# A change to a kernel

A Trainium2 kernel in raw Bass. Each change is traced through the code before it is run; then its result is given, and at the end why.

## The inputs

The reference program's inputs, by name, type and shape:

~~~text
x: float32 [32, 256, 128]
adj: float32 [32, 256, 256]
L0_gnn_w_se: float32 [3, 128]
L0_gnn_b_se: float32 [3]
L0_gnn_conv1_w: float32 [128, 128, 1]
L0_gnn_bn1_g: float32 [128]
L0_gnn_bn1_b: float32 [128]
L0_gnn_bn1_m: float32 [128]
L0_gnn_bn1_v: float32 [128]
L0_gnn_conv2_w: float32 [128, 128, 17]
L0_gnn_bn2_g: float32 [128]
L0_gnn_bn2_b: float32 [128]
L0_gnn_bn2_m: float32 [128]
L0_gnn_bn2_v: float32 [128]
L0_gnn_w_msg: float32 [128, 128]
L0_gnn_b_msg: float32 [128]
L0_gnn_w_ih: float32 [384, 256]
L0_gnn_b_ih: float32 [384]
L0_gnn_w_hh: float32 [384, 128]
L0_gnn_b_hh: float32 [384]
L0_ffn_gate_w: float32 [128, 16]
L0_ffn_gate_b: float32 [16]
L0_ffn_w1: float32 [16, 128, 256]
L0_ffn_w2: float32 [16, 128, 256]
L0_ffn_w3: float32 [16, 256, 128]
L1_gnn_W_t: float32 [128, 128]
L1_gnn_b_t: float32 [128]
L1_gnn_W_h: float32 [128, 128]
L1_gnn_theta: float32 [128, 128]
L1_ffn_gate_w: float32 [128, 8]
L1_ffn_gate_b: float32 [8]
L1_ffn_w1: float32 [8, 128, 512]
L1_ffn_b1: float32 [8, 512]
L1_ffn_w2: float32 [8, 512, 128]
L1_ffn_b2: float32 [8, 128]
L2_gnn_W_rel: float32 [128, 128]
L2_gnn_b_rel: float32 [128]
L2_gnn_W_root: float32 [128, 128]
L2_gnn_ln_gamma: float32 [128]
L2_gnn_ln_beta: float32 [128]
L2_ffn_W_fx: float32 [512, 128]
L2_ffn_b_fx: float32 [512]
L2_ffn_W_x: float32 [512, 128]
L2_ffn_b_x: float32 [512]
L2_ffn_W_slice: float32 [64, 64]
L2_ffn_b_slice: float32 [64]
L2_ffn_temperature: float32 [1, 8, 1, 1]
L2_ffn_hy_in_w: float32 [1168, 512]
L2_ffn_hy_conv_w: float32 [640, 3]
L2_ffn_hy_conv_b: float32 [640]
L2_ffn_hy_dt_bias: float32 [8]
L2_ffn_hy_A_log: float32 [8]
L2_ffn_hy_D: float32 [8]
L2_ffn_hy_fcD_w: float32 [8, 512]
L2_ffn_hy_norm_w: float32 [512]
L2_ffn_hy_out_w: float32 [512, 512]
L2_ffn_out_w: float32 [128, 512]
L2_ffn_out_b: float32 [128]
L3_gnn_Wq: float32 [128, 128]
L3_gnn_Wk: float32 [128, 128]
L3_gnn_Wv: float32 [128, 128]
L3_gnn_Wo: float32 [128, 128]
L3_gnn_bo: float32 [128]
L3_ffn_ln1_w: float32 [128]
L3_ffn_ln2_w: float32 [128]
L3_ffn_wq: float32 [128, 128]
L3_ffn_wk: float32 [64, 128]
L3_ffn_wv: float32 [64, 128]
L3_ffn_wo: float32 [128, 128]
L3_ffn_router_w: float32 [8, 128]
L3_ffn_w1: float32 [8, 341, 128]
L3_ffn_w2: float32 [8, 128, 341]
L3_ffn_w3: float32 [8, 341, 128]
~~~

## The kernel

This version passes the check below. Parts that the changes do not touch are left out, as marked.

~~~python
from contextlib import ExitStack
import numpy as np
import concourse.bass as bass
from concourse import mybir
F32 = mybir.dt.float32
F32R = mybir.dt.float32r
I32 = mybir.dt.int32
U32 = mybir.dt.uint32
ALU = mybir.AluOpType
ACT = mybir.ActivationFunctionType
AX = mybir.AxisListType
ds = bass.ds
P = 128
D = 128
GRAPHS, NODES = 32, 256
TILES = GRAPHS * NODES // P
TURN = 512
TT = TURN // P
TURNS = GRAPHS * NODES // TURN
EPS = 1e-5
RMS_EPS = 1e-6
def every_turn(eng, body, count=TURNS):
    body(0, 0, True, False)
    body(1, 1, False, False)
    with eng.Fori(2, count - 3, 2) as t:
        body(t, 0, False, False)
        body(t + 1, 1, False, False)
    body(count - 2, 0, False, False)
    body(count - 1, 1, False, True)
# ... lines 30 to 33 left out
class Layout:
    def __init__(self, **fields):
        self.at, self.cols = {}, 0
        for name, (rows, cols) in fields.items():
            self.at[name] = (self.cols, rows, cols)
            self.cols += cols
    def view(self, region, name):
        c, rows, cols = self.at[name]
# ... lines 42 to 44 left out
        for name, (c, rows, cols) in self.at.items():
# ... lines 46 to 48 left out
LAYOUT["gnn0"] = Layout(
    conv1=(P, D), conv2=(P, CONV_TAPS * D), w_se=(P, 3), b_se=(3, 1), bn=(P, 8),
    w_msg=(P, D), b_msg=(P, D), w_ih=(P, 6 * D), w_hh=(P, 3 * D), b_ih=(P, 3), b_hh=(P, 3))
SPARE = {"ffn2": 24 * P}
# ... lines 53 to 59 stand in the diff
        def _(sp):
# ... lines 61 to 78 stand in the diff
    then(v, v.tensor_scalar(part[:].bitcast(U32), c.var_eps[:].bitcast(U32), 1, None, ALU.logical_shift_right), sem, 1)
    then(v, v.tensor_scalar(y[:].bitcast(U32), part[:].bitcast(U32), -1.0, float(0x5F3759DF), ALU.mult, ALU.add), sem, 2)
    n = 2
    for _ in range(4):
        then(v, v.scalar_tensor_tensor(part[:], y[:], -0.5, y[:], ALU.mult, ALU.mult), sem, n + 1)
        then(v, v.tensor_tensor(part[:], part[:], c.var_eps[:], ALU.mult), sem, n + 2)
        then(v, v.scalar_tensor_tensor(y[:], part[:], 1.5, y[:], ALU.add, ALU.mult), sem, n + 3)
        n += 3
def normalise(v, c, turn, h):
    for k in range(TT):
        t = turn * TT + k
        ins = v.tensor_scalar(h[:, k, :], c.src[:, t, :], c.rstd[:, ds(t, 1)], c.shift[:, ds(t, 1)],
                              ALU.mult, ALU.add)
    return ins
def finish_rows(v, c, turn, store=True):
# ... lines 94 to 100 stand in the diff
    v.tensor_tensor(c.MV[:, :, 1], even[:, :, 2], odd[:, :, 2], ALU.add)
    then(v, v.tensor_tensor(c.between[:], even[:, :, 1], odd[:, :, 1], ALU.subtract), sem, 1)
    v.tensor_scalar(c.MV[:, :, 0], c.MV[:, :, 0], 0.5, None, ALU.mult)
    then(v, v.scalar_tensor_tensor(c.between[:], c.between[:], 0.25, c.between[:], ALU.mult, ALU.mult), sem, 2)
    then(v, v.scalar_tensor_tensor(c.MV[:, :, 1], c.MV[:, :, 1], 1.0 / n, c.between[:], ALU.mult, ALU.add), sem, 3)
def hold(v, c, cell=1):
    v.tensor_copy(c.tick[:, cell:cell + 1], c.tick[:, 0:1])
def mean_square(v, out, mv, sem, turn, done):
    then(v, v.tensor_tensor(out[:], mv[:, :, 0], mv[:, :, 0], ALU.mult), sem, turn + 1)
    v.scalar_tensor_tensor(out[:], out[:], RMS_EPS, mv[:, :, 1], ALU.add, ALU.add).then_inc(done, 1)
def wait_past(eng, sem, value):
    if not isinstance(value, int) or value > 0:
        eng.wait_ge(sem, value)
def counted(eng, value):
    return value if isinstance(value, int) else eng.to_reg(value)
def tiles4(ap):
    return ap.rearrange("p (k d) -> p k d", k=TT)
def phase_gnn0(nc, c):
# ... lines 119 to 122 left out
    w_hh = w["w_hh"].rearrange("p (g o) -> p g o", g=3)
    SEG = NODES + 2 * CONV_PAD
    with ExitStack() as ctx:
        def sb(name, shape):
            return ctx.enter_context(nc.sbuf_tensor("g0_" + name, shape, F32))
        def sem(name):
            return c.sem("g0_" + name)
        h = sb("h", [P, TT, D])
        hT = [sb(f"hT{i}", [P, TURN]) for i in range(2)]
        def sbr(name, shape):
            return ctx.enter_context(nc.sbuf_tensor("g0_" + name, shape, F32R))
# ... lines 134 to 139 left out
        sT, sqT = of_n[0:3, :], of_n[32:35, :]
# ... lines 141 to 147 left out
        B = c.bank
        consts = sem("consts"); consts_pow = sem("consts_pow"); vlink0 = sem("vlink0")
        h_ready = sem("h_ready")
# ... lines 151 to 153 left out
        s_ps, s_ready, s2_ready = sem("s_ps"), sem("s_ready"), sem("s2_ready")
# ... lines 155 to 159 left out
        ghn_ps, r_ps, z_ps, n_ps = sem("ghn_ps"), sem("r_ps"), sem("z_ps"), sem("n_ps")
        r_ready, z_ready, npre_ready, n_ready = sem("r_ready"), sem("z_ready"), sem("npre_ready"), sem("n_ready")
# ... lines 162 to 167 stand in the diff
                def load(t, par, first, last):
                    if not first and not (isinstance(t, int) and t == 1):
                        sp.wait_ge(A_ready, t - 1)
                    sp.dma_start(adj[par][:], c.adjT[t]).then_inc(adj_ready[par], 16)
                every_turn(sp, load)
            @block.gpsimd
# ... lines 174 to 179 stand in the diff
                v.memset(c1[:], 0.0).then_inc(vlink0, 1)
# ... lines 181 to 200 left out
                v.tensor_tensor(bnc[:, 4:6], bn[:, :, 2], bnc[:, 6:8], ALU.mult).then_inc(vlink0, 1)
# ... lines 202 to 213 stand in the diff
                    v.tensor_tensor(cpad_lo[:, :, CONV_PAD:CONV_PAD + NODES], c1[:],
                                    cpad_hi[:, :, CONV_PAD:CONV_PAD + NODES], ALU.subtract).then_inc(c1_lo_ready, 1)
                    v.wait_ge(s_ready, t + 1)
                    v.tensor_scalar(of_m[0:3, :], sT, 2.0, None, ALU.mult)
                    v.tensor_tensor(of_m[64:67, :], sT, sT, ALU.mult).then_inc(s2_ready, 1)
                    v.wait_ge(msg_ps, t + 1)
                    if not first:
                        v.wait_ge(nmp_ps, t)
# ... lines 222 to 237 stand in the diff
                    v.wait_ge(c2_ps, t + 1)
# ... lines 239 to 244 stand in the diff
                    v.wait_ge(n_ps, t + 1)
# ... lines 246 to 250 left out
                    v.scalar_tensor_tensor(outT[:], B[6][:], 1.0, outT[:], ALU.add, ALU.mult).then_inc(z_part, 1)
# ... lines 252 to 258 stand in the diff
                    a.wait_ge(hT_ps, t + 1)
                    a.activation(hT[par][:], B[0][:], ACT.Copy).then_inc(hT_ready, 1)
                a.wait_ge(consts, 2)
                evac_hT(0, 0)
                def turn(t, par, first, last):
# ... lines 264 to 267 left out
                    for g in range(2):
                        ins = a.activation(cpad_hi[:, g, CONV_PAD:CONV_PAD + NODES], B[1][:, g * NODES:(g + 1) * NODES],
                                           ACT.Relu, bias=shift1, scale=scale1)
                    ins.then_inc(c1_hi_ready, 1)
                    for g in range(2):
                        ins = a.activation(c1[:, g, :], B[1][:, g * NODES:(g + 1) * NODES],
# ... lines 274 to 291 stand in the diff
                    a.activation(B[6][:], B[6][:], ACT.Tanh, bias=rz_half[:, 1:2], scale=0.5).then_inc(z_ready, 1)
# ... lines 293 to 298 stand in the diff
                def to_features(t):
                    pe.wait_ge(h_ready, t + 1)
# ... lines 301 to 309 left out
                def turn(t, par, first, last):
                    hTp = hT[par]
                    pe.wait_ge(hT_ready, t + 1)
# ... lines 313 to 325 stand in the diff
                        pe.wait_ge(taps_split, 1)
                    def taps(weights, rows, a, b):
                        for k in range(a, b):
                            ins = mm(B[1][:].rearrange("p (g n) -> p g n", g=2), weights[:, k, :], rows[:, :, k:k + NODES],
                                     start=(weights is taps_hi and rows is cpad_hi and k == 0),
                                     stop=(rows is cpad_lo and k == CONV_TAPS - 1))
                        return ins
                    taps(taps_hi, cpad_hi, 0, CONV_TAPS)
# ... lines 334 to 339 stand in the diff
                        ins = mm(B[5 + g][:, (k % 2) * NODES:(k % 2 + 1) * NODES], of_m[:, k * P:(k + 1) * P],
# ... lines 341 to 348 stand in the diff
                        to_features(t + 1)
# ... lines 350 to 362 left out
                    for gate, done in ((0, r_ps), (2, n_ps), (1, z_ps)):
# ... lines 364 to 369 stand in the diff
        self.eps, self.capacity = eps, capacity
        self.chunks = -(-hidden // P)
        self.tiles = top * TILES + count
# ... lines 373 to 376 left out
MOE = {
    "ffn0": Experts(16, 256, 2, True),
# ... lines 379 to 384 stand in the diff
REGION = TOKENS + P
NOWHERE = float(1 << 22)
def moe_fields(m):
    return {"gate_w": (P, m.count), "w1": (P, m.count * m.width), "w3": (P, m.count * m.chunks * D),
            "order": (P, m.count), "base": (P, m.count), "tile_row": (P, 2), "token": (P, TILES), "spare": (P, m.tiles)}
LAYOUT["ffn0"] = Layout(gate_b=(P, 16), **moe_fields(MOE["ffn0"]))
LAYOUT["ffn1"] = Layout(gate_b=(P, 8), b1=(P, 8 * 512), b2=(P, 8 * D), **moe_fields(MOE["ffn1"]))
LAYOUT["ffn3"] = Layout(ln2=(P, 1), **moe_fields(MOE["ffn3"]))
# ... lines 393 to 405 stand in the diff
    r.gate = [sb(f"gate{k}", [P, TILES]) for k in range(m.top)]
    r.used = sb("used", [P, m.count])
    r.ones, r.upto = sb("ones", [P, P]), sb("upto", [P, P])
    r.experts, r.offsets = sb("experts", [1, m.tiles // 4], I32), sb("offsets", [1, m.tiles], I32)
# ... lines 410 to 420 stand in the diff
            return ctx.enter_context(nc.sbuf_tensor(f"{name}_r_{n}", shape, dt))
        def sem(n):
            return c.sem(f"{name}_r_{n}")
        self.mean, self.spread, self.between, self.var, self.rstd, self.shift = (
            sb(n, [P, TT]) for n in "mean spread between var rstd shift".split())
# ... lines 426 to 434 left out
        (self.zeroed, self.filled, self.upto_ready, self.merged, self.squared, self.joined, self.rms, self.var_ready,
# ... lines 436 to 438 left out
         self.masked, self.in_rank, self.kept, self.places_ready, self.slots_ready) = (sem(n) for n in (
# ... lines 440 to 444 left out
        (self.best_ready, self.is_best, self.weighed, self.first_ready, self.hot_ready, self.taken_out, self.picked,
         self.place_ready) = ([sem(f"{n}{k}") for k in range(m.top)] for n in (
             "best_ready is_best weighed first_ready hot_ready taken_out picked place_ready").split())
        self.scattered = [c.dma_sem[name, "dispatched", i] for i in range(2)]
# ... lines 449 to 455 left out
    def vector_begin(self, v):
# ... lines 457 to 464 left out
        v.memset(self.r.pad[:, D:D + 1], NOWHERE).then_inc(self.zeroed, 1)
# ... lines 466 to 471 stand in the diff
        v.wait_ge(self.merged, now)
        v.tensor_scalar(self.mean[:], self.mean[:], 0.5, None, ALU.mult)
        v.scalar_tensor_tensor(self.between[:], self.between[:], 0.25, self.between[:], ALU.mult, ALU.mult).then_inc(self.squared, 1)
        v.wait_ge(self.squared, now)
        v.scalar_tensor_tensor(self.spread[:], self.spread[:], 1.0 / D, self.between[:], ALU.mult, ALU.add).then_inc(self.joined, 1)
        v.wait_ge(self.joined, now)
        if "ln2" in self.w:
            v.tensor_tensor(self.between[:], self.mean[:], self.mean[:], ALU.mult).then_inc(self.rms, 1)
            v.wait_ge(self.rms, now)
# ... lines 481 to 503 stand in the diff
# ... lines 504 to 518 left out
        for k in range(m.top):
# ... lines 520 to 523 left out
            v.tensor_tensor(self.eq[:], self.eq[:], self.experts_(w["order"]), ALU.mult).then_inc(self.weighed[k], 1)
# ... lines 525 to 527 left out
            v.tensor_tensor(self.hot[k][:], self.experts_(w["order"]), self.tiles_(self.key), ALU.is_equal).then_inc(self.hot_ready[k], 1)
# ... lines 529 to 549 left out
    def vector_places(self, v, t, par, now):
        m, w, r = self.m, self.w, self.r
        v.tensor_reduce(self.by_expert[:], self.chosen[:].rearrange("p k e -> p e k"), AX.X, ALU.add).then_inc(self.counted, 1)
        v.wait_ge(self.counted, now)
# ... lines 554 to 556 left out
        if m.capacity:
# ... lines 558 to 561 left out
            v.tensor_scalar(self.key[:], self.key[:], float(m.capacity), None, ALU.is_le).then_inc(self.kept, 1)
            v.wait_ge(self.kept, now)
            v.tensor_tensor(r.gate[0][:, ds(t * TT, TT)], self.best[0][:], self.key[:], ALU.mult)
        v.tensor_tensor(self.places[:], rank, self.experts_(w["base"]), ALU.add).then_inc(self.places_ready, 1)
        v.wait_ge(self.places_ready, now)
# ... lines 567 to 572 left out
    def pool_begin(self, g):
        r = self.r
        g.memset(r.ones[:], 1.0)
        g.memset(r.upto[:], 1.0).then_inc(self.filled, 1)
        g.wait_ge(self.filled, 1)
        g.affine_select(out=r.upto[:], in_=r.upto[:], compare_op=ALU.is_ge, fill=0.0, base=0,
# ... lines 579 to 592 stand in the diff
                                     self.h[k][par][:, j, :], None).then_inc(self.scattered[par], 16)
# ... lines 594 to 599 stand in the diff
            a.activation(self.h[1][par][:, :, 0:D], self.h[0][par][:, :, 0:D], ACT.Copy).then_inc(self.second_ready, 1)
    def scalar_hT(self, a, t):
        a.wait_ge(self.hT_ps, t + 1)
        wait_past(a, self.logits_ps, t)
        if "ln2" in self.w:
            a.activation(self.hT[:], self.rows_bank[:], ACT.Copy, scale=self.w["ln2"]).then_inc(self.hT_ready, 1)
        else:
            a.activation(self.hT[:], self.rows_bank[:], ACT.Copy).then_inc(self.hT_ready, 1)
    def scalar_exp(self, a, t):
        a.wait_ge(self.shifted, t + 1)
        a.activation(self.probs[:], self.logits[:], ACT.Exp).then_inc(self.exp_ready, 1)
# ... lines 611 to 616 stand in the diff
    def tensor_logits(self, pe, t):
        E = self.m.count
        pe.wait_ge(self.hT_ready, t + 1)
        wait_past(pe, self.places_ready, t)
        for k in range(TT):
            ins = pe.matmul(self.small[:, k * E:(k + 1) * E], self.hT[:, k * P:(k + 1) * P], self.w["gate_w"], start=True, stop=True)
        ins.then_inc(self.logits_ps, 1)
    def tensor_rank(self, pe, t):
        E, r = self.m.count, self.r
        pe.wait_ge(self.upto_ready, 1)
        pe.wait_ge(self.chosen_ready if self.m.top > 1 else self.hot_ready[0], t + 1)
# ... lines 628 to 631 left out
                      start=False, stop=False, skip_group_check=True)
# ... lines 633 to 639 stand in the diff
                route.pool_begin(g)
                route.pool_rstd(g, 0)
                def turn(t, par, first, last):
                    if not last:
                        route.pool_rstd(g, t + 1)
                    route.pool_dispatch(g, t, par)
                every_turn(g, turn)
                route.pool_end(g)
            @block.vector
# ... lines 649 to 670 stand in the diff
                def turn(t, par, first, last):
                    route.tensor_hT(pe, t, par)
                    route.tensor_logits(pe, t)
                    route.tensor_rank(pe, t)
                every_turn(pe, turn)
def moe_table(nc, c, name, m, w, r):
    E, B = m.count, c.bank
    with ExitStack() as ctx:
        def sb(n, shape, dt=F32):
            return ctx.enter_context(nc.sbuf_tensor(f"{name}_t_{n}", shape, dt))
        def sem(n):
            return c.sem(f"{name}_t_{n}")
# ... lines 683 to 686 left out
        expert, number, first, limit, past, local = (sb(n, [P, 2]) for n in "expert number first limit past local".split())
# ... lines 688 to 696 left out
            def _(pe):
                pe.matmul(B[0][:, 0:E], r.ones[:], r.used[:], start=True, stop=True).then_inc(count_ps, 1)
                pe.wait_ge(spread_ready, 1)
                for k in range(4):
                    ins = pe.matmul(B[1][:, k * P:(k + 1) * P], r.ones[:], spread[:, k, :], start=True, stop=True)
                ins.then_inc(row_ps, 1)
            @block.sync
            def _(sp):
                sp.wait_ge(pads_ready, 1)
                for e in range(E):
                    at = sp.value_load(r.pad_at[0:1, e:e + 1], min_val=0, max_val=(E - 1) * REGION + TOKENS)
                    sp.dma_start(c.sorted_rows[ds(at, P), :], r.pad[:]).then_inc(r.padded, 16)
# ... lines 709 to 737 left out
                done(v.tensor_tensor(passed[:], both(w["order"]), wide(number[:]), ALU.is_equal))
# ... lines 739 to 753 left out
def moe_experts(nc, c, name, m, w, r):
    E, NCH, B = m.count, m.chunks, c.bank
    Q = 4
    QUADS = m.tiles // Q
# ... lines 758 to 761 left out
    with ExitStack() as ctx:
        def sb(n, shape, dt=F32):
            return ctx.enter_context(nc.sbuf_tensor(f"{name}_e_{n}", shape, dt))
        def sem(n):
            return c.sem(f"{name}_e_{n}")
        rows_in = [sb(f"rows_in{i}", [P, Q, ROW]) for i in range(2)]
# ... lines 768 to 778 left out
        gathered, scattered = ([c.dma_sem[name, n, i] for i in range(2)] for n in ("gathered", "scattered"))
# ... lines 780 to 789 left out
        with nc.Block() as block:
# ... lines 791 to 886 left out
            def _(pe):
# ... lines 888 to 925 left out
                def quad(q, par, first, last):
                    now = quad_experts(pe, q)
                    before = now if first else quad_experts(pe, q - 1)
# ... lines 929 to 937 left out
                before = quad_experts(pe, QUADS - 1)
# ... lines 939 to 942 left out
def moe_combine(nc, c, name, m, w, r):
    with ExitStack() as ctx:
        def sb(n, shape, dt=F32):
            return ctx.enter_context(nc.sbuf_tensor(f"{name}_c_{n}", shape, dt))
        def sem(n):
            return c.sem(f"{name}_c_{n}")
# ... lines 949 to 956 left out
            def _(sp):
                def load(t, par, first, last):
                    wait_past(sp, used, t - 1)
                    for k in range(m.top):
                        sp.dma_start(y[par][k][:], c.y_turns[k * TURNS + t]).then_inc(loaded[par], 16)
                every_turn(sp, load)
# ... lines 963 to 987 left out
            def _(a):
                def turn(t, par, first, last):
                    a.wait_ge(loaded[par], 8 * m.top * (t - par) + 16 * m.top)
                    for k in range(TT):
                        ins = a.activation(y[par][0][:, k, :], y[par][0][:, k, :], ACT.Copy, scale=r.gate[0][:, ds(t * TT + k, 1)])
                    ins.then_inc(weighted, 1)
                every_turn(a, turn)
LAYOUT["gnn1"] = Layout(theta=(P, D), w_t=(P, D), w_h=(P, D), b_t=(P, D))
def phase_gnn1(nc, c):
# ... lines 997 to 999 left out
    B = c.bank
    with ExitStack() as ctx:
        def sb(n, shape, dt=F32):
            return ctx.enter_context(nc.sbuf_tensor(f"g1_{n}", shape, dt))
        def sem(n):
            return c.sem(f"g1_{n}")
# ... lines 1006 to 1017 left out
        h_ready, hT_ps, hT_ready = sem("h_ready"), sem("hT_ps"), sem("hT_ready")
# ... lines 1019 to 1026 left out
            def _(sp):
                def load(t, par, first, last):
                    wait_past(sp, agg_ps, t - 1)
                    sp.dma_start(adj[par][:], c.adjT[t]).then_inc(adj_ready[par], 16)
                every_turn(sp, load)
# ... lines 1032 to 1037 left out
                def turn(t, par, first, last):
                    if not last:
                        degree_norm(t + 1, 1 - par)
# ... lines 1041 to 1146 left out
def phase_gnn2(nc, c):
# ... lines 1148 to 1150 left out
    B = c.bank
    def wide(ap):
        return ap[:, None, :].broadcast_to([P, TT, D])
    with ExitStack() as ctx:
        def sb(n, shape, dt=F32):
            return ctx.enter_context(nc.sbuf_tensor(f"g2_{n}", shape, dt))
        def sem(n):
            return c.sem(f"g2_{n}")
# ... lines 1159 to 1168 left out
        hn_ready, hg_ready, h_ready = sem("hn_ready"), sem("hg_ready"), sem("h_ready")
# ... lines 1170 to 1173 left out
            def _(sp):
                def load(t, par, first, last):
                    wait_past(sp, agg_ps, t - 1)
                    sp.dma_start(adj[par][:], c.adjT[t]).then_inc(adj_ready[par], 16)
                every_turn(sp, load)
# ... lines 1179 to 1188 left out
                def turn(t, par, first, last):
                    if not last:
                        front(t + 1, 1 - par)
# ... lines 1192 to 1223 left out
            def _(a):
                def turn(t, par, first, last):
                    a.wait_ge(hT_ps, t + 1)
                    a.activation(hT[par][:], B[0][:], ACT.Copy).then_inc(hT_ready, 1)
                    a.wait_ge(agg_ps, t + 1)
                    a.activation(aggT[:], B[1][:], ACT.Copy).then_inc(agg_ready, 1)
                every_turn(a, turn)
# ... lines 1231 to 1264 left out
def phase_ffn2(nc, c):
# ... lines 1266 to 1275 left out
    B = c.bank
    LG = (B[3], B[2])
# ... lines 1278 to 1281 left out
    with ExitStack() as ctx:
        def sb(n, shape, dt=F32):
            return ctx.enter_context(nc.sbuf_tensor(f"f2_{n}", shape, dt))
        def sem(n):
            return c.sem(f"f2_{n}")
# ... lines 1287 to 1308 left out
        ms, ve, rstd = sb("ms", [P, 1]), sb("ve", [P, 1]), sb("rstdy", [P, 1])
# ... lines 1310 to 1386 left out
                def residual(t):
                    v.wait_ge(fin_ps, t + 1)
                    then(v, v.tensor_tensor(c.xs[:], tiles4(B[4][:]), c.X[:, ds(t * TT, TT), :], ALU.add), x_sum, t + 1)
                    then(v, v.tensor_tensor(c.xs[:], c.xs[:], w["out_b"][:, None, :].broadcast_to([P, TT, D]), ALU.add), x_done, t + 1)
                    finish_rows(v, c, t)
# ... lines 1392 to 1754 left out
def phase_attention(nc, c, name):
# ... lines 1756 to 1758 left out
    B = c.bank
# ... lines 1760 to 1762 left out
    QUADS = U // 4
    SPAN = [(0, 128), (128, 256)] if causal else [(0, 256), (256, 256)]
    BLOCKS = [(0, 0, 0), (1, 0, 128), (1, 1, 256)] if causal else [(0, 0, 0), (1, 0, 128), (0, 1, 256), (1, 1, 384)]
    WIDTH = 384 if causal else 512
    SCORE_BANKS = [B[2], B[3], B[5]] if causal else [B[2], B[3], B[5], B[6]]
    PV_BANK = B[6] if causal else B[7]
# ... lines 1769 to 1787 left out
    with ExitStack() as ctx:
        def sb(n, shape, dt=F32):
            return ctx.enter_context(nc.sbuf_tensor(f"{name}_{n}", shape, dt))
        def sem(n):
            return c.sem(f"{name}_{n}")
# ... lines 1793 to 1825 left out
        with nc.Block() as block:
            @block.sync
            def _(sp):
                if not causal:
                    def load(t, par, first, last):
                        if not first:
                            wait_past(sp, low_ready, (t - 1) * U)
                        sp.dma_start(nla[par][:], c.adj[t]).then_inc(adj_ready[par], 16)
                    every_turn(sp, load)
# ... lines 1835 to 1848 left out
                def turn(t, par, first, last):
                    if not last:
                        front(t + 1, 1 - par)
# ... lines 1852 to 1967 left out
            def _(a):
# ... lines 1969 to 1989 left out
                def exp(t, par, u):
# ... lines 1991 to 1994 left out
                    bank = SCORE_BANKS[bank_of[u]]
                    for qt, (c0, keys) in enumerate(SPAN):
                        ins = a.activation(prob[u % 4][:, c0:c0 + keys], bank[:, c0:c0 + keys], ACT.Exp,
                                           bias=low[u % 4][:, qt:qt + 1], scale=-1.0,
# ... lines 1999 to 2056 left out
            def _(pe):
# ... lines 2058 to 2105 left out
                def turn_T(t, u):
# ... lines 2107 to 2109 left out
                    for qt, kt, col in BLOCKS:
                        src = SPAN[qt][0] + kt * P
                        ins = pe.transpose(B[4][:, col:col + P], prob[u % 4][:, src:src + P], c.ident[:])
                    ins.then_inc(pt_ps, 1)
                def product_v(t, par, quad):
# ... lines 2115 to 2120 left out
                    for kt in range(2):
                        for j in range(4):
# ... lines 2123 to 2126 left out
                            if causal and kt == 1:
                                dst, src = PV_BANK[32 * j:32 * j + 32, half + P:half + NODES], pT[:, 256:384]
                            else:
                                dst, src = out, pT[:, kt * 256:kt * 256 + 256]
# ... lines 2131 to 2209 left out
def program(nc, dram, order):
    with ExitStack() as ctx:
        c = Core()
        c.order, c.dram = order, dram
        c.adjT, c.adj = (dram[n].rearrange("(t k p) n -> t p k n", p=P, k=4) for n in ("adjT", "adj"))
        def sb(name, shape, dt=F32):
            return ctx.enter_context(nc.sbuf_tensor(name, shape, dt))
        c.sem = lambda name: ctx.enter_context(nc.semaphore(name))
        c.X = sb("X", [P, TILES, D])
        c.ST, c.MV, c.between = sb("ST", [P, TILES, 6]), sb("MV", [P, TILES, 2]), sb("between", [P, TILES])
        c.xs = sb("xs", [P, TT, D])
        c.tick = sb("tick", [P, 6])
        c.var_eps, c.rstd, c.shift, c.minus_half = (sb(n, [P, TILES]) for n in ("var_eps", "rstd", "shift", "minus_half"))
# ... lines 2223 to 2226 left out
        c.block = {n: arena[:, 0:cols[k]] if k % 2 == 0 else arena[:, size - cols[k]:size] for k, n in enumerate(order)}
# ... lines 2228 to 2232 left out
        c.bank = [ctx.enter_context(nc.psum_tensor(f"bank{i}", [P, 512], F32)) for i in range(8)]
        c.dma_sem = {(name, n, i): c.sem(f"{name}_{n}{i}") for name in MOE for n in ("dispatched", "gathered", "scattered", "padded") for i in range(1 if n == "padded" else 2)}
        c.w_ready = {n: c.sem("w_ready_" + n) for n in order}
# ... lines 2236 to 2243 left out
        with nc.Block() as block:
            @block.sync
            def _(sp):
                sp.dma_start(c.block[order[0]], dram[order[0]]).then_inc(c.w_ready[order[0]], 16)
                for k in range(4):
                    sp.dma_start(c.X[:, 16 * k:16 * k + 16, :], x_tiles[:, 16 * k:16 * k + 16, :]).then_inc(x_in[k], 16)
            @block.gpsimd
            def _(g):
                g.memset(c.minus_half[:], -0.5)
                g.memset(c.tick[:], 0.0)
                g.memset(c.ident[:], 0.0).then_inc(zeroed, 1)
                g.wait_ge(zeroed, 1)
                g.affine_select(out=c.ident[:], in_=c.ident[:], compare_op=ALU.not_equal, fill=1.0, base=0,
                                pattern=[[-1, P]], channel_multiplier=1).then_inc(ident_ready, 1)
            @block.vector
            def _(v):
                for k in range(4):
                    v.wait_ge(x_in[k], 16)
                    with v.Fori(4 * k, 4 * k + 4) as t:
                        for i in range(TT):
                            tile = ds(t * TT + i, 1)
                            v.bn_stats(c.ST[:, tile, :], c.X[:, tile, :])
        for k, name in enumerate(order):
# ... lines 2267 to 2285 stand in the diff
                for k in range(4):
                    sp.dma_start(out_tiles[:, 16 * k:16 * k + 16, :], c.X[:, 16 * k:16 * k + 16, :]).then_inc(x_out, 16)
                sp.wait_ge(x_out, 64)
def rows(a):
# ... lines 2290 to 2292 left out
    return dict(order=rows(m.count - np.arange(m.count)), base=rows(np.arange(m.count) * REGION - 1),
                tile_row=P * (lane + P * np.arange(2)), token=lane + P * np.arange(TILES),
                spare=2 * TOKENS + lane + P * np.arange(m.tiles))
def layout_arrays(inp):
# ... lines 2297 to 2306 left out
    for name, prefix in (("ffn0", "L0_ffn_"), ("ffn1", "L1_ffn_")):
        a, m = of(prefix), MOE[name]
        first = np.concatenate([a["w1"], a["w2"]], 2) if m.gated else a["w1"]
        second = a["w3"] if m.gated else a["w2"]
# ... lines 2311 to 2353 left out
    second = np.zeros((m.count, 3 * P, D), np.float32)
    second[:, 0:m.hidden] = a["w2"].transpose(0, 2, 1)
    first = np.concatenate([a["w1"], a["w3"]], 1)
# ... lines 2357 to 2374 left out
~~~

## The check

Each version is built for the chip and then run in the instruction-level simulator with its race detector on. The run must end, and the outputs must be finite and agree with the reference within bounds. A version can fail by a data race, a semaphore race, a deadlock, NaN or inf, wrong values, a read of memory that it has not written, or a refusal by the build. The simulator fills memory that was never written with NaN and refuses most reads of bytes that still belong to an earlier tile.

## Change 1, to the kernel above

~~~diff
--- before.py
+++ after.py
@@ -53,7 +53,7 @@
 class Core:
     pass
 def begin_phase(nc, c, name, nxt):
-    s = {k: c.sem(f"{name}_{k}") for k in ("merged", "var_eps", "rstd", "squared")}
+    s = {k: c.sem(f"{name}_{k}") for k in ("merged", "var_eps", "rstd")}
     k = c.order.index(name)
     with nc.Block() as block:
         @block.sync
@@ -61,18 +61,13 @@
             if nxt:
                 sp.dma_start(c.block[nxt], c.dram[nxt]).then_inc(c.w_ready[nxt], 16)
             sp.wait_ge(c.w_ready[name], 16)
-        @block.vector
-        def _(v):
-            mean_variance(v, c, s["merged"])
-            if name == "ffn3":
-                mean_square(v, c.var_eps, c.MV, s["squared"], 0, s["var_eps"])
-            else:
+        if name not in MOE:
+            @block.vector
+            def _(v):
+                mean_variance(v, c, s["merged"])
                 v.tensor_scalar(c.var_eps[:], c.MV[:, :, 1], EPS, None, ALU.add).then_inc(s["var_eps"], 1)
-            v.wait_ge(s["var_eps"], 1)
-            rsqrt(v, c, s["rstd"])
-            if name == "ffn3":
-                v.memset(c.shift[:], 0.0)
-            else:
+                v.wait_ge(s["var_eps"], 1)
+                rsqrt(v, c, s["rstd"])
                 v.scalar_tensor_tensor(c.shift[:], c.MV[:, :, 0], -1.0, c.rstd[:], ALU.mult, ALU.mult)
 def rsqrt(v, c, sem):
     y, part = c.rstd, c.between
@@ -94,7 +89,8 @@
     if store:
         v.tensor_scalar(c.X[:, ds(turn * TT, TT), :], c.xs[:], 1.0, None, ALU.mult)
     for k in range(TT):
-        v.bn_stats(c.ST[:, ds(turn * TT + k, 1), :], c.xs[:, k, :])
+        ins = v.bn_stats(c.ST[:, ds(turn * TT + k, 1), :], c.xs[:, k, :])
+    return ins
 def mean_variance(v, c, sem):
     even, odd, n = c.ST[:, :, 0:3], c.ST[:, :, 3:6], D
     v.tensor_tensor(c.MV[:, :, 0], even[:, :, 1], odd[:, :, 1], ALU.add)
@@ -162,6 +158,7 @@
         outT_ready, out_ps, x_done = sem("outT_ready"), sem("out_ps"), sem("x_done")
         msg_biased = sem("msg_biased")
         r_gh, h_minus_n, z_part = sem("r_gh"), sem("h_minus_n"), sem("z_part")
+        route = Route(nc, c, "ffn0", c.moe, ctx, B[2], B[2])
         with nc.Block() as block:
             @block.sync
             def _(sp):
@@ -174,6 +171,18 @@
             def _(g):
                 g.wait_ge(consts, 1)
                 g.tensor_tensor(bnc[:, 6:8], bnc[:, 4:6], c.minus_half[:, 0:2], ALU.pow).then_inc(consts_pow, 1)
+                route.pool_begin(g)
+                def turn(t, par, first, last):
+                    if first:
+                        return
+                    route.pool_rstd(g, t - 1)
+                    if not (isinstance(t, int) and t == 1):
+                        route.pool_dispatch(g, t - 2, par)
+                every_turn(g, turn)
+                route.pool_rstd(g, TURNS - 1)
+                route.pool_dispatch(g, TURNS - 2, 0)
+                route.pool_dispatch(g, TURNS - 1, 1)
+                route.pool_end(g)
             @block.vector
             def _(v):
                 bn = w["bn"].rearrange("p (l k) -> p l k", l=2)
@@ -202,12 +211,17 @@
                 v.wait_ge(vlink0, 7)
                 v.tensor_tensor(bnc[:, 1:4:2], bn[:, :, 1], bnc[:, 4:6], ALU.subtract).then_inc(consts, 1)
                 normalise(v, c, 0, h).then_inc(h_ready, 1)
+                route.vector_begin(v)
                 def residual(t):
                     v.wait_ge(out_ps, t + 1)
                     then(v, v.tensor_tensor(c.xs[:], c.X[:, ds(t * TT, TT), :], tiles4(B[0][:]), ALU.add),
                          x_done, t + 1)
-                    finish_rows(v, c, t)
-                def turn(t, par, first, last):
+                    finish_rows(v, c, t).then_inc(route.rows_in, 1)
+                def turn(t, par, first, last):
+                    second = isinstance(t, int) and t == 1
+                    before = None if first else counted(v, t)
+                    if not first and not second:
+                        route.vector_places(v, t - 2, par, counted(v, t - 1))
                     v.wait_ge(c1_ready, t + 1)
                     if not first:
                         v.wait_ge(c2_ps, t)
@@ -222,16 +236,19 @@
                     then(v, v.tensor_tensor(msg[:], tiles4(B[3][:]), w["b_msg"][:, None, :].broadcast_to([P, TT, D]),
                                             ALU.add), msg_biased, t + 1)
                     v.tensor_scalar(msg[:], msg[:], 0.0, None, ALU.max).then_inc(msg_ready, 1)
+                    if not first:
+                        residual(t - 1)
+                        route.vector_stats(v, t - 1, before)
                     v.wait_ge(ghn_ps, t + 1)
                     v.tensor_scalar(ghb[:], B[4][:], w["b_hh"][:, 2:3], 0.5, ALU.add, ALU.mult)
-                    if not first:
-                        residual(t - 1)
                     v.wait_ge(exp_ready, t + 1)
                     v.wait_ge(adj_ready[par], 8 * (t - par) + 16)
                     for j in range(2):
                         ins = v.tensor_tensor(A[:, 2 * j:2 * j + 2, :], B[5 + j][:].rearrange("p (m n) -> p m n", m=2),
                                               adj[par][:, 2 * j:2 * j + 2, :], ALU.mult)
                     ins.then_inc(A_ready, 1)
+                    if not first:
+                        route.vector_shift(v, t - 1, 1 - par, before)
                     if not last:
                         v.wait_ge(hT_ps, t + 1)
                         normalise(v, c, t + 1, h).then_inc(h_ready, 1)
@@ -239,6 +256,8 @@
                     if not first:
                         v.wait_ge(xconv_ready, t)
                     v.scalar_tensor_tensor(q[:], B[1][:], scale2, hT[par][:], ALU.mult, ALU.add).then_inc(xpre_ready, 1)
+                    if not first:
+                        route.vector_pick(v, t - 1, before)
                     v.wait_ge(r_ready, t + 1)
                     v.scalar_tensor_tensor(e[:], B[5][:], 1.0, ghb[:], ALU.add, ALU.mult).then_inc(r_gh, 1)
                     v.wait_ge(r_gh, t + 1)
@@ -252,7 +271,12 @@
                     v.wait_ge(z_part, t + 1)
                     v.scalar_tensor_tensor(outT[:], outT[:], 0.5, B[7][:], ALU.mult, ALU.add).then_inc(outT_ready, 1)
                 every_turn(v, turn)
+                route.vector_places(v, TURNS - 2, 0, TURNS - 1)
                 residual(TURNS - 1)
+                route.vector_stats(v, TURNS - 1, TURNS)
+                route.vector_shift(v, TURNS - 1, 1, TURNS)
+                route.vector_pick(v, TURNS - 1, TURNS)
+                route.vector_places(v, TURNS - 1, 1, TURNS)
             @block.scalar
             def _(a):
                 def evac_hT(t, par):
@@ -274,18 +298,24 @@
                                            ACT.Relu, bias=shift1, scale=scale1)
                     ins.then_inc(c1_ready, 1)
                     a.wait_ge(s_ps, t + 1)
-                    a.activation(sT, B[2][0:3, :], ACT.Identity, bias=w["b_se"])
-                    a.activation(sqT, B[2][0:3, :], ACT.Square, bias=w["b_se"]).then_inc(s_ready, 1)
+                    a.activation(sT, B[4][0:3, :], ACT.Identity, bias=w["b_se"])
+                    a.activation(sqT, B[4][0:3, :], ACT.Square, bias=w["b_se"]).then_inc(s_ready, 1)
                     a.wait_ge(dist_ps, t + 1)
                     for j in range(2):
                         ins = a.activation(B[5 + j][:], B[5 + j][:], ACT.Exp)
                     ins.then_inc(exp_ready, 1)
+                    if not first:
+                        route.scalar_rows(a, t - 1, 1 - par)
+                        route.scalar_second(a, t - 1, 1 - par)
+                        route.scalar_hT(a, t - 1)
                     if not last:
                         evac_hT(t + 1, 1 - par)
                     a.wait_ge(nmp_ps, t + 1)
                     a.activation(nmp[:], B[3][:], ACT.Copy).then_inc(nmp_ready, 1)
                     a.wait_ge(xpre_ready, t + 1)
                     a.activation(xconv[:], q[:], ACT.Relu, bias=shift2).then_inc(xconv_ready, 1)
+                    if not first:
+                        route.scalar_exp(a, t - 1)
                     a.wait_ge(r_ps, t + 1)
                     a.activation(B[5][:], B[5][:], ACT.Tanh, bias=rz_half[:, 0:1], scale=0.5).then_inc(r_ready, 1)
                     a.wait_ge(z_ps, t + 1)
@@ -293,6 +323,10 @@
                     a.wait_ge(npre_ready, t + 1)
                     a.activation(B[7][:], e[:], ACT.Tanh, bias=w["b_ih"][:, 2:3]).then_inc(n_ready, 1)
                 every_turn(a, turn)
+                route.scalar_rows(a, TURNS - 1, 1)
+                route.scalar_second(a, TURNS - 1, 1)
+                route.scalar_hT(a, TURNS - 1)
+                route.scalar_exp(a, TURNS - 1)
             @block.tensor
             def _(pe):
                 mm = pe.matmul
@@ -313,13 +347,14 @@
                     if not first:
                         pe.wait_ge(xpre_ready, t)
                     mm(B[1][:], w["conv1"], hTp[:], start=True, stop=True).then_inc(c1_ps, 1)
-                    mm(B[2][0:3, :], w["w_se"], hTp[:], start=True, stop=True).then_inc(s_ps, 1)
+                    mm(B[4][0:3, :], w["w_se"], hTp[:], start=True, stop=True).then_inc(s_ps, 1)
                     if not first:
                         pe.wait_ge(nmp_ready, t)
                     for k in range(TT):
                         ins = mm(B[3][:, k * P:(k + 1) * P], hTp[:, k * P:(k + 1) * P], w["w_msg"], start=True, stop=True)
                     ins.then_inc(msg_ps, 1)
-                    mm(B[4][:], w_hh[:, 2, :], hTp[:], start=True, stop=True).then_inc(ghn_ps, 1)
+                    if not first and not (isinstance(t, int) and t == 1):
+                        route.tensor_rank(pe, t - 2)
                     pe.wait_ge(c1_hi_ready, t + 1)
                     pe.wait_ge(c1_ready, t + 1)
                     if first:
@@ -334,6 +369,7 @@
                     if not first:
                         to_tokens(t - 1)
                     pe.wait_ge(s_ready, t + 1)
+                    mm(B[4][:], w_hh[:, 2, :], hTp[:], start=True, stop=True).then_inc(ghn_ps, 1)
                     pe.wait_ge(s2_ready, t + 1)
                     for k in range(4):
                         g = k // 2
@@ -341,8 +377,12 @@
                                  of_n[:, g * NODES:(g + 1) * NODES], start=True, stop=True)
                     ins.then_inc(dist_ps, 1)
                     taps(taps_lo, cpad_hi, 0, CONV_TAPS)
+                    if not first:
+                        route.tensor_hT(pe, t - 1, 1 - par)
                     pe.wait_ge(c1_lo_ready, t + 1)
                     taps(taps_hi, cpad_lo, 0, CONV_TAPS).then_inc(c2_ps, 1)
+                    if not first:
+                        route.tensor_logits(pe, t - 1)
                     if not last:
                         if not first:
                             pe.wait_ge(x_done, t)
@@ -364,6 +404,10 @@
                         mm(B[5 + gate][:], w_ih[:, 0, gate, :], xconv[:], start=False, stop=True).then_inc(done, 1)
                 every_turn(pe, turn)
                 to_tokens(TURNS - 1)
+                route.tensor_rank(pe, TURNS - 2)
+                route.tensor_hT(pe, TURNS - 1, 1)
+                route.tensor_logits(pe, TURNS - 1)
+                route.tensor_rank(pe, TURNS - 1)
 class Experts:
     def __init__(self, count, hidden, top, gated, eps=0.0, capacity=None):
         self.count, self.hidden, self.top, self.gated = count, hidden, top, gated
@@ -379,6 +423,7 @@
     "ffn1": Experts(8, 512, 1, False, capacity=int(np.ceil(1.25 * TILES * P / 8))),
     "ffn3": Experts(8, 341, 2, True, eps=1e-9),
 }
+ROUTED_BEFORE = {"ffn0"}
 FLT_MAX = 3.4028234e38
 TOKENS = TILES * P
 ROW = D + 4
@@ -393,13 +438,12 @@
 def phase_moe(nc, c, name):
     m, L = MOE[name], LAYOUT[name]
     w = {n: L.view(c.block[name], n) for n in L.at}
-    with ExitStack() as ctx:
-        r = Core()
-        moe_state(nc, c, name, m, r, ctx)
+    r = c.moe
+    if name not in ROUTED_BEFORE:
         moe_router(nc, c, name, m, w, r)
-        moe_table(nc, c, name, m, w, r)
-        moe_experts(nc, c, name, m, w, r)
-        moe_combine(nc, c, name, m, w, r)
+    moe_table(nc, c, name, m, w, r)
+    moe_experts(nc, c, name, m, w, r)
+    moe_combine(nc, c, name, m, w, r)
 def moe_state(nc, c, name, m, r, ctx):
     def sb(n, shape, dt=F32):
         return ctx.enter_context(nc.sbuf_tensor(f"{name}_{n}", shape, dt))
@@ -410,11 +454,12 @@
     r.pad_at, r.pad = sb("pad_at", [1, m.count], I32), sb("pad", [P, ROW])
     r.padded = c.dma_sem[name, "padded", 0]
 class Route:
-    def __init__(self, nc, c, name, r, ctx, rows_bank, small_bank):
+    def __init__(self, nc, c, name, r, ctx, rows_bank, small_bank, in_phase=True):
         m, L = MOE[name], LAYOUT[name]
         self.c, self.m, self.r, self.name = c, m, r, name
         self.w = {n: L.view(c.block[name], n) for n in L.at}
         self.src = c.X1 if name == "ffn3" else c.X
+        self.rows_in = c.sem(f"{name}_r_rows_in") if in_phase else None
         self.rows_bank, self.small = rows_bank, small_bank
         E = m.count
         def sb(n, shape, dt=F32):
@@ -466,6 +511,9 @@
     def vector_stats(self, v, t, now):
         c, at = self.c, ds(t * TT, TT)
         even, odd = c.ST[:, at, 0:3], c.ST[:, at, 3:6]
+        wait_past(v, self.shift_ready, t)
+        if self.rows_in:
+            v.wait_ge(self.rows_in, now)
         v.tensor_tensor(self.mean[:], even[:, :, 1], odd[:, :, 1], ALU.add)
         v.tensor_tensor(self.spread[:], even[:, :, 2], odd[:, :, 2], ALU.add)
         v.tensor_tensor(self.between[:], even[:, :, 1], odd[:, :, 1], ALU.subtract).then_inc(self.merged, 1)
@@ -481,23 +529,13 @@
             v.scalar_tensor_tensor(self.var[:], self.between[:], RMS_EPS, self.spread[:], ALU.add, ALU.add).then_inc(self.var_ready, 1)
         else:
             v.tensor_scalar(self.var[:], self.spread[:], EPS, None, ALU.add).then_inc(self.var_ready, 1)
-    def vector_rows(self, v, t, par, now):
+    def vector_shift(self, v, t, par, now):
         m, w = self.m, self.w
+        wait_past(v, self.scattered[par], 8 * TT * m.top * (t - par))
+        for k in range(m.top):
+            v.tensor_scalar(self.h[k][par][:, :, D], w["token"][:, ds(t * TT, TT)], float(k * TOKENS), None, ALU.add)
         v.wait_ge(self.rstd_ready, now)
-        rms = "ln2" in w
-        if not rms:
-            v.scalar_tensor_tensor(self.shift[:], self.mean[:], -1.0, self.rstd[:], ALU.mult, ALU.mult).then_inc(self.shift_ready, 1)
-            v.wait_ge(self.shift_ready, now)
-        wait_past(v, self.scattered[par], 8 * TT * m.top * (t - par))
-        for k in range(TT):
-            row = self.src[:, ds(t * TT + k, 1), :]
-            if rms:
-                v.tensor_scalar(self.h[0][par][:, k, 0:D], row, self.rstd[:, k:k + 1], None, ALU.mult)
-            else:
-                v.tensor_scalar(self.h[0][par][:, k, 0:D], row, self.rstd[:, k:k + 1], self.shift[:, k:k + 1], ALU.mult, ALU.add)
-        for k in range(m.top):
-            ins = v.tensor_scalar(self.h[k][par][:, :, D], w["token"][:, ds(t * TT, TT)], float(k * TOKENS), None, ALU.add)
-        ins.then_inc(self.h_ready, 1)
+        v.scalar_tensor_tensor(self.shift[:], self.mean[:], -1.0, self.rstd[:], ALU.mult, ALU.mult).then_inc(self.shift_ready, 1)
     def vector_pick(self, v, t, now):
         m, w, r = self.m, self.w, self.r
         v.wait_ge(self.logits_ps, now)
@@ -579,14 +617,14 @@
                         pattern=[[1, P]], channel_multiplier=-1).then_inc(self.upto_ready, 1)
     def pool_rstd(self, g, t):
         g.wait_ge(self.var_ready, t + 1)
+        wait_past(g, self.h_ready, t)
         g.tensor_tensor(self.rstd[:], self.var[:], self.c.minus_half[:, 0:TT], ALU.pow).then_inc(self.rstd_ready, 1)
     def pool_dispatch(self, g, t, par):
         top = self.m.top
         done, rows = counted(g, top * (t + 1)), counted(g, t + 1)
         g.wait_ge(self.zeroed, 2)
         g.wait_ge(self.slots_ready, done)
-        if top > 1:
-            g.wait_ge(self.second_ready, rows)
+        g.wait_ge(self.second_ready if top > 1 else self.h_ready, rows)
         for k in range(top):
             for j in range(TT):
                 g.indirect_dma_start(self.c.sorted_rows, bass.IndirectOffsetOnAxis(self.slot[k][par][:, j:j + 1], 0),
@@ -594,6 +632,15 @@
     def pool_end(self, g):
         for par in range(2):
             g.wait_ge(self.scattered[par], 16 * TT * self.m.top * (TURNS // 2))
+    def scalar_rows(self, a, t, par):
+        a.wait_ge(self.shift_ready, t + 1)
+        for k in range(TT):
+            row, out = self.src[:, ds(t * TT + k, 1), :], self.h[0][par][:, k:k + 1, 0:D]
+            if "ln2" in self.w:
+                ins = a.activation(out, row, ACT.Copy, scale=self.rstd[:, k:k + 1])
+            else:
+                ins = a.activation(out, row, ACT.Identity, bias=self.shift[:, k:k + 1], scale=self.rstd[:, k:k + 1])
+        ins.then_inc(self.h_ready, 1)
     def scalar_second(self, a, t, par):
         if self.m.top > 1:
             a.wait_ge(self.h_ready, t + 1)
@@ -611,6 +658,8 @@
     def tensor_hT(self, pe, t, par):
         pe.wait_ge(self.h_ready, t + 1)
         wait_past(pe, self.hT_ready, t)
+        if self.rows_bank is self.small:
+            wait_past(pe, self.places_ready, t)
         for k in range(TT):
             ins = pe.transpose(self.rows_bank[:, k * P:(k + 1) * P], self.h[0][par][:, k, 0:D], self.c.ident[:])
         ins.then_inc(self.hT_ps, 1)
@@ -633,7 +682,7 @@
         pe.matmul(self.small_part(1), r.ones[:], self.experts_(r.used), start=False, stop=True).then_inc(self.rank_ps, 1)
 def moe_router(nc, c, name, m, w, r):
     with ExitStack() as ctx:
-        route = Route(nc, c, name, r, ctx, c.bank[0], c.bank[1])
+        route = Route(nc, c, name, r, ctx, c.bank[0], c.bank[1], in_phase=False)
         with nc.Block() as block:
             @block.gpsimd
             def _(g):
@@ -649,22 +698,25 @@
             def _(v):
                 route.vector_begin(v)
                 route.vector_stats(v, 0, 1)
-                route.vector_rows(v, 0, 0, 1)
+                route.vector_shift(v, 0, 0, 1)
                 def turn(t, par, first, last):
                     now, then_ = counted(v, t + 1), counted(v, t + 2)
                     if not last:
                         route.vector_stats(v, t + 1, then_)
                     route.vector_pick(v, t, now)
                     if not last:
-                        route.vector_rows(v, t + 1, 1 - par, then_)
+                        route.vector_shift(v, t + 1, 1 - par, then_)
                     route.vector_places(v, t, par, now)
                 every_turn(v, turn)
             @block.scalar
             def _(a):
+                route.scalar_rows(a, 0, 0)
                 def turn(t, par, first, last):
                     route.scalar_hT(a, t)
                     route.scalar_second(a, t, par)
                     route.scalar_exp(a, t)
+                    if not last:
+                        route.scalar_rows(a, t + 1, 1 - par)
                 every_turn(a, turn)
             @block.tensor
             def _(pe):
@@ -2267,19 +2319,25 @@
             if name == "att3":
                 c.X1 = sb("X1", [P, TILES, D])
             c.src = c.X1 if name == "ffn3" else c.X
+            nxt = order[k + 1] if k + 1 < len(order) else None
+            if nxt in MOE:
+                c.moe, c.moe_memory = Core(), ExitStack()
+                moe_state(nc, c, nxt, MOE[nxt], c.moe, c.moe_memory)
             with ExitStack() as phase:
                 used = []
                 def sem(n):
                     used.append(phase.enter_context(nc.semaphore(n)))
                     return used[-1]
                 c.sem = sem
-                begin_phase(nc, c, name, order[k + 1] if k + 1 < len(order) else None)
+                begin_phase(nc, c, name, nxt)
                 PHASES[name](nc, c)
                 with nc.Block() as block:
                     @block.gpsimd
                     def _(g):
                         for one in used:
                             g.sem_clear(one)
+            if name in MOE:
+                c.moe_memory.close()
         with nc.Block() as block:
             @block.sync
             def _(sp):
~~~

### Trace

1. The diff, in order.
- `begin_phase`: statistics run only when `name not in MOE`; the `squared` semaphore goes. The `sp` lines are unchanged.
- `finish_rows` returns its last `bn_stats`.
- `phase_gnn0`: builds `Route(..., "ffn0", c.moe, ctx, B[2], B[2])`. Pool, vector, scalar and tensor streams gain routing, with turn t routing t-1 and t-2.
- `sT`/`sqT` and the `w_se` matmul move from B[2] to B[4]; the `ghn` matmul moves after `s_ready`.
- `phase_moe`: uses `c.moe` and skips the router for ffn0.
- `Route`: adds `rows_in`; `vector_rows` becomes `vector_shift` plus `scalar_rows`; `pool_rstd`, `pool_dispatch` and `tensor_hT` gain waits.
- `moe_router`: reordered onto the new methods.
- `program`: allocates `c.moe` one phase early and closes it after the MoE phase.

2. Removed statistics. Does a MoE phase still read `c.rstd` or `c.shift`? The printed Route uses its own `self.rstd` and `self.shift`, computed from `c.ST`. `c.minus_half` is memset at the start of the program. ffn2 is not among the printed MOE names and keeps the block. Nothing printed loses its producer.

3. B[4] sharing. In turn t, PE writes `B[4][0:3]`, scalar reads it twice, and the second read raises `s_ready`. PE waits `s_ready >= t+1` before the `ghn` matmul. Vector then reads B[4] into `ghb`. The next `w_se` matmul follows `pe.wait_ge(xpre_ready, t)`, whose producer comes after `ghb` on the vector queue. The PSUM page of the Trainium skill calls that queue strict FIFO, so the bank is free. Closed.

4. B[2] now holds rows, logits and rank. For turn 5:
- `tensor_rank(3)` waits for the picks of 3, `vector_places(3)` reads it, and `places_ready` becomes 4.
- `tensor_hT(4)` waits `places_ready >= 4`, then writes all 512 columns.
- `scalar_hT(4)` reads them and raises `hT_ready` to 5; `tensor_logits(4)` waits for 5 before writing columns 0:64.
- `vector_pick(4)` waits `logits_ps`, and `tensor_rank(4)` comes in turn 6 behind `chosen_ready`.

The logits matmuls use `start=True`, so bits left by the transposes are cleared across the bank. No two engines meet in B[2]. The first start flags in `tensor_rank` are left out.

5. Is there a cycle? In turn t, PE performs rank(t-2), to_tokens(t-1), distances, hT(t-1), logits(t-1), to_features(t+1). Rank(t-2) needs pick(t-2), which vector does in turn t-1. Vector does places(t-2), then residual(t-1), which needs to_tokens(t-1), then stats. Pool gives rstd(t-1), vector gives shift(t-1), and scalar gives rows, second and hT before `evac_hT(t+1)`. `scalar_exp(t-1)` follows `xconv`, whose `xpre_ready` precedes `vector_pick`. Turn 0 routes nothing, and turn 1 skips places, rank and dispatch. The tail does places and rank for 14, then all of 15. Every wait points backwards, so no cycle appears.

6. Double buffers. `vector_shift(t)` waits `8*TT*2*(t-par)`: for t=2 this is 128, which is 16 * 4 * 2 from dispatch 0. Dispatch 0 sits in Pool turn 2 and shift(2) in vector turn 3, so it is reachable. `scalar_rows` writes `h[0][par]` after `shift_ready`, hence after that wait. Slots are rewritten later still. `self.rstd` is protected by `wait_past(g, self.h_ready, t)` and `self.mean` by `wait_past(v, self.shift_ready, t)`. `rows_in` orders the `bn_stats` result with the reading. The scatter's token column precedes `shift_ready` on vector and reaches Pool through `second_ready`. These close.

7. Who writes the routing weights before their first read? `self.w` views `c.block["ffn0"]`. In gnn0, `vector_shift` reads `w["token"]`, `tensor_logits` reads `self.w["gate_w"]`, and the pick reads `w["order"]`. The writer is in `begin_phase("gnn0")`: `sp.dma_start(c.block[nxt], c.dram[nxt]).then_inc(c.w_ready[nxt], 16)`. The wait beside it is `sp.wait_ge(c.w_ready[name], 16)`, with name = gnn0. Before the change the readers ran in phase ffn0, whose own `begin_phase` waits `w_ready["ffn0"]`; that protection does not reach a reader one phase earlier.

8. Does something else order it? Could a later `adj` DMA on `sp` imply it? The DMA page of the Trainium skill states that two DMAs through the same engine or queue are not ordered and that the ordering is the completion semaphore. `adj_ready` is another semaphore; whether its full count implies the earlier load is left open. No changed hunk adds a wait on `w_ready["ffn0"]`; `pool_begin`, printed whole, has none. Could the end of the `begin_phase` block wait for the transfer? The explicit `w_ready[name]` wait, and the load of `order[0]` left in flight across an earlier block, indicate that blocks do not complete DMAs issued on `sp`. Part of `vector_begin` and of the gnn0 set-up is left out; the printed lines hold no wait on `w_ready["ffn0"]` ahead of this access.

9. Which read meets it first? Turn 1: `v.tensor_scalar(self.h[k][par][:, :, D], w["token"][:, ds(t * TT, TT)], ...)`, then the `gate_w` matmul. The ffn0 block has several megabytes of experts, so the data may have landed in time, but no semaphore orders it and a race detector does not depend on timing.

10. Space and semaphores. Two-buffer row tiles `h` take about 8.25 KiB per partition and `hT` 2 KiB; the total cannot be formed. The routing semaphores add some tens to a count that looks under the 256 on the core, of which some are reserved.

11. Weighing. Banks, buffers and waits between the engines close. The weights' read in gnn0 against the prefetch DMA stays open, with no printed wait on `w_ready["ffn0"]`. A data race is forecast.

Verdict before the run: it fails with a data race (chance of passing: 33 in 100).

### Result

The version passed the check.

## Why change 1 passed

A near version failed with a data race:

~~~text
RaceCondition: Single-core race (core 0)
READ(ST) without proper synchronization with prior op WRITE(ST) which is DVE instruction #141, but this READ is only synchronized with DVE instructions through #139.
Prior Instruction I-734 : DVE BNStats out=[dt.float32@ST_set:[[384, 128], [1, 6]]] in=[dt.float32@xs_set:[[512, 128], [1, 128]]] 
Current Instruction I-738 : DVE TensorTensor out=[dt.float32@ffn0_r_mean_set:[[4, 128], [1, 4]]] in=[dt.float32@ST_set+1:[[384, 128], [6, 4]], dt.float32@ST_set+4:[[384, 128], [6, 4]]] op=AluOpType.add 
~~~

From that version to this one (the hunks that bear on the fault; one other is left out):

~~~diff
--- before.py
+++ after.py
@@ -90,5 +90,6 @@
         v.tensor_scalar(c.X[:, ds(turn * TT, TT), :], c.xs[:], 1.0, None, ALU.mult)
     for k in range(TT):
-        v.bn_stats(c.ST[:, ds(turn * TT + k, 1), :], c.xs[:, k, :])
+        ins = v.bn_stats(c.ST[:, ds(turn * TT + k, 1), :], c.xs[:, k, :])
+    return ins
 def mean_variance(v, c, sem):
     even, odd, n = c.ST[:, :, 0:3], c.ST[:, :, 3:6], D
@@ -216,5 +217,5 @@
                     then(v, v.tensor_tensor(c.xs[:], c.X[:, ds(t * TT, TT), :], tiles4(B[0][:]), ALU.add),
                          x_done, t + 1)
-                    finish_rows(v, c, t)
+                    finish_rows(v, c, t).then_inc(route.rows_in, 1)
                 def turn(t, par, first, last):
                     second = isinstance(t, int) and t == 1
@@ -454,9 +455,10 @@
     r.padded = c.dma_sem[name, "padded", 0]
 class Route:
-    def __init__(self, nc, c, name, r, ctx, rows_bank, small_bank):
+    def __init__(self, nc, c, name, r, ctx, rows_bank, small_bank, in_phase=True):
         m, L = MOE[name], LAYOUT[name]
         self.c, self.m, self.r, self.name = c, m, r, name
         self.w = {n: L.view(c.block[name], n) for n in L.at}
         self.src = c.X1 if name == "ffn3" else c.X
+        self.rows_in = c.sem(f"{name}_r_rows_in") if in_phase else None
         self.rows_bank, self.small = rows_bank, small_bank
         E = m.count
@@ -510,4 +512,7 @@
         c, at = self.c, ds(t * TT, TT)
         even, odd = c.ST[:, at, 0:3], c.ST[:, at, 3:6]
+        wait_past(v, self.shift_ready, t)
+        if self.rows_in:
+            v.wait_ge(self.rows_in, now)
         v.tensor_tensor(self.mean[:], even[:, :, 1], odd[:, :, 1], ALU.add)
         v.tensor_tensor(self.spread[:], even[:, :, 2], odd[:, :, 2], ALU.add)
@@ -677,5 +683,5 @@
 def moe_router(nc, c, name, m, w, r):
     with ExitStack() as ctx:
-        route = Route(nc, c, name, r, ctx, c.bank[0], c.bank[1])
+        route = Route(nc, c, name, r, ctx, c.bank[0], c.bank[1], in_phase=False)
         with nc.Block() as block:
             @block.gpsimd
~~~

The riskiest new access is `vector_stats(v, t - 1, before)`. It reads `c.ST` right after `residual(t - 1)` wrote it on the same Vector queue; with routing in its own phase, a phase boundary lay between.

`finish_rows` now returns its last `bn_stats`, which carries `.then_inc(route.rows_in, 1)`, and `vector_stats` does `v.wait_ge(self.rows_in, now)`. In turn t both values are t; at the tail both are 16. The wait follows the fourth `bn_stats` on a FIFO queue. `in_phase=False` leaves `rows_in` as None in `moe_router`, where nothing would increment it.

The near version had neither the increment nor the wait. Its message names the pair: BNStats I-734 writes `ST_set` at offset 0 (tile 0), and I-738 reads it into `ffn0_r_mean_set`. Reads were synchronized only through #139, likely the `xs` add that `x_done` covers; the X store and the `bn_stats` come after it.

The deciding rule is in the message and the Trainium skill's VectorE page: queue order and DRAIN do not make a same-engine read-after-write safe; a semaphore does.

The added `shift_ready` and `h_ready` waits guard rewrites of `mean` and `rstd`; removing either alone was not run.

On a chip. No chip run of this version is shown, and a pass in the simulator leaves that open.

The trace in hindsight. Step 7's lines are true; steps 8 and 9 went wrong, and step 11 rests its forecast on them. They took "no printed wait" on `w_ready["ffn0"]` for "no order", and step 8 supported this with "indicate that blocks do not complete DMAs". That is an inference: a later `sp.wait_ge(c.w_ready[name], 16)` does not show what a block's end does. Of the two routing set-up methods only `pool_begin` was seen whole; `vector_begin`, which precedes the first `w["token"]` read, was not, and step 8 said so. The run passed, so the simulator saw the weights' reads as ordered. Step 9 stated flatly that "no semaphore orders it", which the printed lines could not show; its open race is not in the passing version by the detector's account.

Step 6 did name the real protection, "`rows_in` orders the `bn_stats` result with the reading", but in one clause: it counted no values, and did not treat it as the new same-engine hazard. `finish_rows(v, c, t).then_inc(route.rows_in, 1)` and `wait_ge(self.rows_in, now)` showed before the run that this hazard was closed.

To carry over. When a consumer moves from a later phase into the producer's phase on the same Vector queue, find the semaphore between the write and the read and match its counts in the first and last turns, since queue order does not cover it. An order that the printed lines leave open is a doubt, not a finding.
